# A change to a kernel

A Trainium2 kernel in Tile for eight cores. Each change is traced through the code before it is run; then its result is given, and at the end why.

## The inputs

From the reference program:

~~~python
kernel_name = 'mk_cond_resid_d2_seqx_r8_b22b8f'
~~~

The reference program's inputs, by name, type and shape, before any split over the cores:

~~~text
x: bfloat16 [32, 128, 128]
fside_Bx1x1024x16_0: bfloat16 [32, 1, 128, 16]
cond_1024: bfloat16 [32, 128]
L0_cond_W: bfloat16 [128, 128]
L0_cond_fc_bias: bfloat16 [128]
L1_cond_gate_w: bfloat16 [384, 4]
L1_cond_gate_b: bfloat16 [4]
L1_cond_time_w: bfloat16 [128, 8]
L1_cond_time_b: bfloat16 [8]
L1_cond_ew1: bfloat16 [4, 128, 512]
L1_cond_eb1: bfloat16 [4, 512]
L1_cond_ew2: bfloat16 [4, 512, 128]
L1_cond_eb2: bfloat16 [4, 128]
L1_cond_sw1: bfloat16 [128, 512]
L1_cond_sb1: bfloat16 [512]
L1_cond_sw2: bfloat16 [512, 128]
L1_cond_sb2: bfloat16 [128]
~~~

## The kernel

This version passes the check below.

~~~python
import numpy as np
import ml_dtypes
import concourse.bass as bass
import concourse.tile as tile
from concourse import mybir
from concourse.libnrt import (
    PhysicalAddress,
    get_dma_mask_from_physical,
    logical_to_physical_core_id,
)
ACT = mybir.ActivationFunctionType
OP = mybir.AluOpType
AX = mybir.AxisListType
ENG = mybir.EngineType
BF = mybir.dt.bfloat16
F32 = mybir.dt.float32
U32 = mybir.dt.uint32
B = 4
L = 128
D = 128
E = 4
H = 512
NC = 4
R = 16
T = B * L
LH = 42
W1 = H + NC + 1
WB = W1 + 128
FULL = (3,)
ACT_BIAS = (1, 2)
NEG = -1.0e9
NFULL, NHP, NWP = 128.0, 86.0, 86.0
PAD = -1.0e38
WARM = 4
HF = L // 2
def input_shard_spec():
    core = ("core_a", "core_b", "hbm")
    return {
        "x": (core, None, None),
        "fside_Bx1x1024x16_0": (core, None, None, None),
        "cond_1024": (core, None),
    }
def _token_masks():
    see = np.ones((E, L), np.float32)
    see[1, LH : 2 * LH] = 0.0
    see[2, 0:LH] = 0.0
    see = np.concatenate([see[:, 0::2], see[:, 1::2]], axis=1)
    c = np.zeros((32, NC, L), np.float32)
    for i in range(NC):
        c[i, i, :] = 1.0
    c[4] = NEG * (1.0 - see[1])
    c[5] = NEG * (1.0 - see[2])
    m = np.zeros((32, L), np.float32)
    m[0:E] = see
    m[E] = 1.0
    return np.concatenate([c.reshape(32, NC * L), m], axis=1).astype(ml_dtypes.bfloat16)
def _columns():
    c = np.zeros((128, 2 + E), np.float32)
    c[:, 0] = np.arange(128)
    c[E, 1] = 1.0
    tok = np.concatenate([np.arange(0, L, 2), np.arange(1, L, 2)])
    c[:, 2:] = 1.0
    c[(tok >= LH) & (tok < 2 * LH), 2 + 1] = 0.0
    c[tok < LH, 2 + 2] = 0.0
    return c
def _batch_constants():
    c = np.zeros((5, B, L), np.float32)
    for b in range(B):
        c[b, b, :] = 1.0
    c[4] = 1.0
    return c.reshape(5, B * L).astype(ml_dtypes.bfloat16)
def kernel(tc: tile.TileContext, ins: dict, outs: list) -> None:
    nc = tc.nc
    out = outs[0]
    x, fs, cond = ins["x"], ins["fside_Bx1x1024x16_0"], ins["cond_1024"]
    g = lambda n: ins["L1_cond_" + n]
    cs_d = nc.inline_tensor(_token_masks(), name="token_masks")
    cc_d = nc.inline_tensor(_columns(), name="consts_columns")
    cr_d = nc.inline_tensor(_batch_constants(), name="consts_batch")
    with (
        tc.sbuf_pool(name="w", bufs=1) as wp,
        tc.psum_pool(name="ps", bufs=1) as pp,
    ):
        def S(shape, dt, name):
            return wp.tile(shape, dt, name=name)
        def P(shape, dt, name, tag="big"):
            return pp.tile(shape, dt, name=name, tag=tag, bufs={"big": 4, "a": 3, "small": 1}[tag])
        x_sb = S([128, 4, 128], BF, "x_sb")
        v_sb = S([128, 128], BF, "v_sb")
        v4 = S([128, B, 128], BF, "v4")
        w_sb = S([128, 128], BF, "w_sb")
        ident = S([128, 128], BF, "ident")
        warm = S([128, 512], BF, "warm")
        lh_aug = S([128, 128], BF, "lh_aug")
        rh_aug = S([128, B, L], BF, "rh_aug")
        cst = S([128, H + L], BF, "cst")
        col = S([128, 2 + E], F32, "col")
        eb1p = S([128, E, 128], BF, "eb1p")
        sb1b = S([128, NC], BF, "sb1b")
        sb1 = S([128, NC], F32, "sb1")
        sw1 = S([128, H], BF, "sw1")
        sw2 = S([128, NC, D], BF, "sw2")
        ew1 = S([128, E, WB], BF, "ew1")
        ew2 = S([128, E, H], BF, "ew2")
        bout = S([128, D], BF, "bout")
        gw = S([128, 3, E], BF, "gw")
        gb = S([128, E], BF, "gb")
        tw = S([128, 2 * E], BF, "tw")
        tb1 = S([128, 2 * E], F32, "tb1")
        one8 = S([128, 2 * E], F32, "one8")
        gn = S([128, 3, E], F32, "gn")
        tb = S([128, 2 * E], BF, "tb")
        ones = S([128, 128], F32, "ones")
        one0 = S([128, 128], F32, "one0")
        sft8 = S([128, B, 8], F32, "sft8")
        pgs = S([128, B, 8], F32, "pgs")
        rhf = rh_aug[:].rearrange("q b l -> q (b l)")
        with tc.manual_schedule(engines={ENG.PE, ENG.Activation, ENG.DVE, ENG.Pool, ENG.SP}):
            nc.vector.memset(v4[:], 0.0)
            nc.vector.memset(lh_aug[64:128, :], 0.0)
            nc.vector.memset(warm[:], 0.0)
            nc.vector.memset(v_sb[:, B * R:128], 0.0)
            nc.vector.memset(rhf[64:128, :], 0.0)
            nc.vector.memset(bout[:], 0.0)
            nc.vector.memset(ones[:], 1.0)
            nc.vector.memset(one0[:], 0.0)
            nc.vector.memset(one0[0:1, :], 1.0)
            nc.vector.memset(sft8[:], PAD)
            nc.vector.memset(pgs[:], 0.0)
            nc.vector.memset(cst[32:64, :], 0.0)
            nc.vector.memset(cst[64:128, :], 0.0)
            nc.vector.memset(gn[:, 0, :], 1.0 / NFULL)
            nc.vector.memset(gn[:, 1, :], 1.0 / NHP)
            nc.vector.memset(gn[:, 2, :], 1.0 / NWP)
            nc.vector.memset(one8[:, 0:E], 1.0)
            nc.vector.memset(one8[:, E:2 * E], 0.0)
            nc.gpsimd.memset(ident[:], 1.0)
            nc.gpsimd.affine_select(out=ident[:], in_=ident[:], pattern=[[-1, 128]], compare_op=OP.is_equal,
                                    fill=0.0, base=0, channel_multiplier=1)
            dg = S([128, 2], F32, "dg")
            nc.scalar.activation(dg[:, 0:1], warm[:, 0:1], ACT.Gelu)
            v_diag = bass.AP(v4.tensor, v4[:].offset, [list(v4[:].ap[0]), [128 + R, B], [1, R]])
            nc.sync.dma_start(out=x_sb[:], in_=x[:, :, :].flatten().rearrange("(p j i) -> p j i", p=128, j=4))
            nc.scalar.dma_start(out=w_sb[:], in_=ins["L0_cond_W"][:, :])
            nc.scalar.dma_start(out=tb[:], in_=g("time_b")[:].unsqueeze(0).to_broadcast([128, 2 * E]))
            nc.sync.dma_start(out=v_diag, in_=fs[:, 0, :, :].rearrange("b i r -> i b r"))
            nc.sync.dma_start(out=lh_aug[68:69, :], in_=ins["L0_cond_fc_bias"][:].unsqueeze(0))
            nc.sync.dma_start(out=gw[:], in_=g("gate_w")[:, :].rearrange("(c p) e -> p c e", p=128))
            nc.sync.dma_start(out=sw1[:], in_=g("sw1")[:, :])
            nc.sync.dma_start(out=sb1b[:], in_=g("sb1")[:].rearrange("(p c) -> p c", c=NC))
            nc.sync.dma_start(out=ew1[:, :, H:H + NC], in_=g("eb1")[:, :].rearrange("e (p c) -> p e c", c=NC))
            nc.sync.dma_start(out=sw2[:], in_=g("sw2")[:, :].rearrange("(p c) d -> p c d", c=NC))
            nc.sync.dma_start(out=ew1[:, :, 0:H], in_=g("ew1")[:, :, :].rearrange("e d h -> d e h"))
            nc.sync.dma_start(out=cst[0:32, :], in_=cs_d[:, :])
            nc.sync.dma_start(out=col[:], in_=cc_d[:, :])
            nc.sync.dma_start(out=ew2[:], in_=g("ew2")[:, :, :].rearrange("e (p c) d -> p e (c d)", c=NC))
            nc.gpsimd.dma_start(out=lh_aug[64:68, :], in_=cond[:, :])
            nc.gpsimd.dma_start(out=rhf[64:69, :], in_=cr_d[:, :])
            nc.gpsimd.dma_start(out=tw[:], in_=g("time_w")[:, :])
            nc.gpsimd.dma_start(out=gb[:], in_=g("gate_b")[:].unsqueeze(0).to_broadcast([128, E]))
            wm_ps = P([128, 512], F32, "wm_ps", "a")
            def busy(n, wm_ps=wm_ps):
                nc.tensor.matmul(wm_ps[:, 0:n], warm[:, 0:128], warm[:, 0:n], start=True, stop=True)
            for _ in range(WARM):
                busy(512)
            xT = S([128, T], BF, "xT")
            xTv = xT[:].rearrange("i (b t p h) -> i h t b p", b=B, t=2, h=2)
            xp = [P([128, 2, 128], BF, f"xp{h}") for h in range(2)]
            for j in range(4):
                nc.tensor.transpose(xp[j // 2][:, j % 2, :], x_sb[:, j, :], ident[:])
            nc.vector.tensor_copy(v_sb[:, 0:B * R].rearrange("i (b r) -> i b r", b=B), v_diag)
            for h in range(2):
                bs = slice(2 * h, 2 * h + 2)
                ph = slice(64 * h, 64 * h + 64)
                nc.vector.tensor_copy(xTv[:, 0, :, bs, :], xp[0][:, :, ph].rearrange("i t (b p) -> i t b p", b=2))
                nc.scalar.copy(xTv[:, 1, :, bs, :], xp[1][:, :, ph].rearrange("i t (b p) -> i t b p", b=2))
            sm_ps = P([128, 256], BF, "sm_ps", "a")
            nc.tensor.transpose(sm_ps[:, 128:256], w_sb[:], ident[:])
            nc.tensor.transpose(sm_ps[:, 0:128], v_sb[:], ident[:])
            wT = S([128, 128], BF, "wT")
            busy(256)
            nc.scalar.copy(wT[:], sm_ps[:, 128:256])
            nc.scalar.copy(lh_aug[0:64, :], sm_ps[0:64, 0:128])
            x1T = S([128, T], BF, "x1T")
            sp = P([128, 128], F32, "sp", "small")
            condT = sp[:, 0:4]
            mod_ps = sp[:, 24:24 + 2 * E * B].rearrange("p (b e) -> p b e", b=B)
            lg_ps = sp[:, 56:56 + 8 * B]
            yps = []
            z_ps = [P([128, L], F32, f"z1_ps{b}") for b in range(B)]
            zv = lambda b: z_ps[b][:]
            for b in range(B):
                nc.tensor.matmul(zv(b), v4[:, b, :], xT[:, b * L:(b + 1) * L], start=True, stop=True, skip_group_check=True)
            for b in range(B):
                if b % 2 == 0:
                    nc.vector.tensor_scalar(rh_aug[0:64, b, :], z_ps[b][0:64, :], 1.0 / (L * R), None, OP.mult)
                else:
                    nc.scalar.mul(rh_aug[0:64, b, :], z_ps[b][0:64, :], 1.0 / (L * R))
            for h in range(2):
                y_ps = P([128, 256], F32, f"y_ps{h}", "a")
                nc.tensor.matmul(y_ps[:], wT[:], xT[:, h * 256:(h + 1) * 256], start=True, stop=False)
                yps.append(y_ps)
                if h == 0:
                    nc.tensor.matmul(condT, lh_aug[:], ident[:, 64:68], start=True, stop=True)
            sig = S([128, B], F32, "sig")
            nc.scalar.activation(sig[:], condT, ACT.Tanh, scale=0.5)
            for h in range(2):
                sl = slice(h * 256, (h + 1) * 256)
                nc.tensor.matmul(yps[h][:], lh_aug[:], rhf[:, sl], start=False, stop=True)
            gl = []
            for h in range(2):
                gl.append(S([128, 256], BF, f"gl{h}"))
                nc.scalar.activation(gl[h][:], yps[h][:], ACT.Gelu)
            nc.scalar.activation(dg[:, 1:2], warm[:, 0:1], ACT.Gelu_apprx_tanh)
            nc.scalar.dma_start(out=bout[E:E + 1, :], in_=g("sb2")[:].unsqueeze(0))
            nc.scalar.dma_start(out=bout[0:E, :], in_=g("eb2")[:, :])
            fill_ps = P([128, 512], F32, "fill_ps", "a")
            busy(256, fill_ps)
            G = S([128, E, 4], F32, "G")
            gs = S([128, 3, E], F32, "gs")
            nc.gpsimd.tensor_tensor(gs[:], gw[:], gn[:], OP.mult)
            nc.gpsimd.tensor_tensor(G[:, :, 0:2], gs[:, 1:3, :].rearrange("p c e -> p e c"),
                                    gs[:, 0, :].unsqueeze(2).to_broadcast([128, E, 2]), OP.add)
            nc.gpsimd.tensor_tensor(G[:, :, 2:4], G[:, :, 0:1].to_broadcast([128, E, 2]),
                                    gs[:, 2, :].unsqueeze(2).to_broadcast([128, E, 2]), OP.add)
            nc.gpsimd.tensor_tensor(tb1[:], tb[:], one8[:], OP.add)
            nc.vector.memset(eb1p[:], 0.0)
            nc.vector.memset(eb1p[:, 1, 4:5], 1.0)
            nc.vector.memset(eb1p[:, 2, 5:6], 1.0)
            silu = S([128, B], F32, "silu")
            nc.vector.scalar_tensor_tensor(silu[:], sig[:], 1.0, condT, OP.add, OP.mult)
            pm = S([128, B, 2 * E], F32, "pm")
            nc.vector.scalar_tensor_tensor(pm[:], silu[:].unsqueeze(2).to_broadcast([128, B, 2 * E]), 0.5,
                                           tw[:].unsqueeze(1).to_broadcast([128, B, 2 * E]), OP.mult, OP.mult)
            nc.tensor.matmul(mod_ps.rearrange("p b e -> p (b e)"), ones[:], pm[:].rearrange("p b e -> p (b e)"), start=True, stop=True)
            busy(512, fill_ps)
            nc.gpsimd.tensor_copy(sb1[:], sb1b[:])
            nc.gpsimd.tensor_copy(eb1p[:, :, 0:NC], ew1[:, :, H:H + NC])
            m1 = S([128, B, 2 * E], F32, "m1")
            for h in range(2):
                sl = slice(h * 256, (h + 1) * 256)
                nc.vector.tensor_tensor(x1T[:, sl], gl[h][:], xT[:, sl], OP.add)
            nc.vector.tensor_tensor(m1[:], mod_ps, tb1[:].unsqueeze(1).to_broadcast([128, B, 2 * E]), OP.add)
            segs = S([128, 4, B], F32, "segs")
            gbs = S([128, B, E], F32, "gbs")
            Gs = S([128, B, E, 4], F32, "Gs")
            x1p = x1T[:].rearrange("d (b t q) -> d b t q", b=B, t=2)
            x1s = x1p[:, :, :, 0:HF - 1].rearrange("d b t (s q) -> d b s t q", s=3)
            def segments(h):
                bs = slice(2 * h, 2 * h + 2)
                nc.vector.tensor_reduce(segs[:, 0:3, bs].rearrange("d s b -> d b s"), x1s[:, bs, :, :, :], AX.XY, OP.add)
            segments(0)
            nc.gpsimd.tensor_tensor(Gs[:], G[:].unsqueeze(1).to_broadcast([128, B, E, 4]),
                                    m1[:, :, 0:E].unsqueeze(3).to_broadcast([128, B, E, 4]), OP.mult)
            segments(1)
            nc.gpsimd.tensor_tensor(segs[:, 3, :], x1p[:, :, 0, HF - 1], x1p[:, :, 1, HF - 1], OP.add)
            nc.gpsimd.tensor_tensor(gbs[:], m1[:, :, 0:E], gb[:].unsqueeze(1).to_broadcast([128, B, E]), OP.mult)
            nc.gpsimd.tensor_tensor(sft8[:, :, 0:4], gbs[:], m1[:, :, E:2 * E], OP.add)
            pg = S([128, B, E, 4], F32, "pg")
            nc.vector.tensor_tensor(pg[:], segs[:].rearrange("d s b -> d b s").unsqueeze(2).to_broadcast([128, B, E, 4]), Gs[:], OP.mult)
            nc.vector.tensor_reduce(pgs[:, :, 0:4], pg[:], AX.X, OP.add)
            eb_ps = P([128, E, 128], F32, "eb_ps", "a")
            def bias_columns():
                for e in range(E):
                    nc.tensor.matmul(eb_ps[:, e, :], eb1p[:, e, :], ident[:], start=(e == 0), stop=(e == E - 1), skip_group_check=True)
            banks = [P([128, 4, D], F32, f"acc{i}", "a") for i in range(3)]
            def acc(b, k=0):
                return banks[b % 3][:, 3 if b == 3 else k, :]
            def residual():
                for b in (0, 3, 1, 2):
                    nc.tensor.matmul(acc(b), x1T[:, b * L:(b + 1) * L], ident[:], start=(b != 3), stop=False, skip_group_check=True)
            hs = S([128, NC, T], BF, "hs")
            sw1v = sw1[:].rearrange("d (p c) -> d c p", c=NC)
            def shared1(c):
                h_ps = P([128, T], F32, "h_ps")
                nc.tensor.matmul(h_ps[:], sw1v[:, c, :], x1T[:], start=True, stop=True)
                return h_ps
            def shared_act(c, h_ps):
                nc.scalar.activation(hs[:, c, :], h_ps[:], ACT.Gelu_apprx_tanh, bias=sb1[:, c:c + 1])
            hps = [shared1(c) for c in range(NC - 1)]
            bias_columns()
            nc.tensor.matmul(lg_ps, one0[:], sft8[:].rearrange("p b e -> p (b e)"), start=True, stop=False)
            nc.tensor.matmul(lg_ps, ones[:], pgs[:].rearrange("p b e -> p (b e)"), start=False, stop=True)
            nc.vector.tensor_copy(ew1[:, :, W1:WB], eb_ps[:])
            hps.append(shared1(NC - 1))
            residual()
            for c in range(NC - 1):
                shared_act(c, hps[c])
            z8 = lg_ps.rearrange("p (b e) -> p b e", b=B)
            vmax = S([128, B, 8], F32, "vmax")
            idx = S([128, B, 8], U32, "idx")
            def top(b):
                nc.vector.max(vmax[:, b, :], z8[:, b, :])
            def top_index(b):
                nc.vector.max_index(idx[:, b, :], vmax[:, b, :], z8[:, b, :])
            for b in range(B):
                top(b)
                if b == 2:
                    top_index(0)
            touch = S([128, 2], BF, "touch")
            nc.vector.tensor_copy(touch[:], ew1[:, 0, H - 1:H + 1])
            df = S([128, B, E], F32, "df")
            nc.gpsimd.tensor_tensor(df[:], vmax[:, :, 0:4], vmax[:, :, 0:1].to_broadcast([128, B, E]), OP.subtract)
            nc.gpsimd.tensor_copy(ew1[:, :, H + NC], col[:, 2:2 + E])
            th = S([128, B, E], F32, "th")
            nc.scalar.activation(th[:], df[:], ACT.Tanh, scale=0.5)
            shared_act(NC - 1, hps[NC - 1])
            def shared2(c):
                for b in range(B):
                    nc.tensor.matmul(acc(b), hs[:, c, b * L:(b + 1) * L], sw2[:, c, :], start=False, stop=False, skip_group_check=True)
            why = "max_index over four gate logits followed by -1e38 padding: the top two are below four"
            ew1f = ew1[:].rearrange("d e h -> d (e h)")
            ew2f = ew2[:].rearrange("p e c -> p (e c)")
            w1s, w2s, hp, bsel = {}, {}, {}, {}
            late = {}
            on_act = lambda b, k: k == 1 and b in ACT_BIAS
            def load_index(eng, b0, b1):
                _, vals = nc.values_load_multi_w_load_instructions(
                    idx[0:1, b0:b1, 0:2], engines={eng}, min_val=0, max_val=3, skip_runtime_bounds_check_because=why)
                return {(b, k): vals[2 * (b - b0) + k] for b in range(b0, b1) for k in range(2)}
            def fetch1(b, k):
                n = W1 if on_act(b, k) else WB
                w1s[b, k] = S([128, n], BF, f"w1s{b}{k}")
                nc.vector.tensor_copy(w1s[b, k][:], ew1f[:, bass.ds(ev[b, k] * WB, n)])
                if on_act(b, k):
                    bsel[b, k] = S([128, NC + 1], F32, f"bsel{b}{k}")
                    nc.vector.tensor_copy(bsel[b, k][:], w1s[b, k][:, H:W1])
            def fetch2(b, k):
                w2s[b, k] = S([128, H], BF, f"w2s{b}{k}")
                if b in FULL:
                    nc.vector.tensor_scalar(w2s[b, k][:], ew2f[:, bass.ds(ev[b, k] * H, H)], wk[:, b, k:k + 1], None, OP.mult)
                elif k == 1 and b not in ACT_BIAS:
                    nc.vector.tensor_scalar(w2s[b, k][:], ew2f[:, bass.ds(ev[b, k] * H, H)], ex[:, b, 1:2], None, OP.mult)
                else:
                    nc.gpsimd.tensor_copy(w2s[b, k][:], ew2f[:, bass.ds(pv[b, k] * H, H)])
            wk = S([128, B, 2], F32, "wk")
            oh = S([128, B, 2], F32, "oh")
            wp_ = S([128, B], F32, "wp")
            mrow = S([128, B, L], BF, "mrow")
            def up(b, k):
                p_ps = P([128, NC, L], F32, "p_ps")
                wv = w1s[b, k][:, 0:H].rearrange("d (p c) -> d c p", c=NC)
                if not on_act(b, k):
                    nc.tensor.matmul(p_ps[:].rearrange("p c l -> p (c l)"), w1s[b, k][:, W1:WB], cst[:, 0:H], start=True, stop=False, skip_group_check=True)
                for c in range(NC):
                    nc.tensor.matmul(p_ps[:, c, :], wv[:, c, :], x1T[:, b * L:(b + 1) * L], start=(c == 0 and on_act(b, k)),
                                     stop=(c == NC - 1), skip_group_check=True)
                hp[b, k] = S([128, NC, L], BF, f"hp{b}{k}")
                if b < 3:
                    up_act(b, k, p_ps)
                else:
                    late[b, k] = p_ps
            def up_act(b, k, p_ps):
                if not on_act(b, k):
                    nc.scalar.activation(hp[b, k][:], p_ps[:], ACT.Gelu_apprx_tanh)
                else:
                    for c in range(NC):
                        nc.scalar.activation(hp[b, k][:, c, :], p_ps[:, c, :], ACT.Gelu_apprx_tanh, bias=bsel[b, k][:, c:c + 1])
            def part(b, k):
                return 0 if b in FULL else 2 if on_act(b, k) else 1
            def down(b, k):
                for c in range(NC):
                    nc.tensor.matmul(acc(b, part(b, k)), hp[b, k][:, c, :], w2s[b, k][:, c * D:(c + 1) * D], start=False,
                                     stop=(k == 1 and c == NC - 1), skip_group_check=True)
            def out_bias(b):
                nc.tensor.matmul(acc(b), mrow[:, b, :], bout[:], start=False, stop=False, skip_group_check=True)
            gat = [S([HF, 8, 2 * D], BF, f"gather{b}") for b in range(B)]
            o_sb = [S([HF, 2 * D], BF, f"o_sb{b}") for b in range(B)]
            s_sb = [S([128, D], F32, f"s_sb{b}") for b in range(B)]
            def shared_copy(b):
                nc.scalar.copy(s_sb[b][:], acc(b))
            t_sb = {b: S([128, D], F32, f"t_sb{b}") for b in ACT_BIAS}
            wm = S([128, B], F32, "wm")
            def token_weight(b):
                nc.vector.tensor_tensor(wm[:, b:b + 1], bsel[b, 1][:, NC:NC + 1], wk[:, b, 1:2], OP.mult)
            def half_finish(b):
                nc.vector.scalar_tensor_tensor(t_sb[b][:], acc(b, 1), wk[:, b, 0:1], s_sb[b][:], OP.mult, OP.add)
            def finish(b):
                for t in range(2):
                    ps = slice(t * HF, (t + 1) * HF)
                    dst = o_sb[b][:, t * D:(t + 1) * D]
                    if b in FULL:
                        nc.scalar.copy(dst, acc(b)[ps, :])
                    elif b in ACT_BIAS:
                        nc.vector.scalar_tensor_tensor(dst, acc(b, 2)[ps, :], wm[ps, b:b + 1], t_sb[b][ps, :], OP.mult, OP.add)
                    else:
                        nc.vector.scalar_tensor_tensor(dst, acc(b, 1)[ps, :], wk[ps, b, 0:1], s_sb[b][ps, :], OP.mult, OP.add)
            ev = load_index(ENG.DVE, 0, 1)
            pv = load_index(ENG.Pool, 0, 1)
            shared2(0)
            shared2(1)
            shared2(2)
            fetch1(0, 0)
            for b in range(1, B):
                top_index(b)
            fetch1(0, 1)
            den = S([128, B, E], F32, "den")
            nc.vector.tensor_scalar(den[:], th[:], -1.0, 1.0, OP.mult, OP.add)
            nc.vector.reciprocal(den[:], den[:])
            ex = S([128, B, E], F32, "ex")
            ev.update(load_index(ENG.DVE, 1, B))
            up(0, 0)
            up(0, 1)
            fetch2(0, 0)
            pv.update(load_index(ENG.Pool, 1, B))
            fetch1(1, 0)
            up(1, 0)
            zs = S([128, B], F32, "zs")
            e12 = S([128, B], F32, "e12")
            nc.vector.scalar_tensor_tensor(ex[:], th[:], 1.0, den[:], OP.add, OP.mult)
            fetch1(1, 1)
            up(1, 1)
            shared2(3)
            nc.vector.tensor_reduce(zs[:], ex[:], AX.X, OP.add)
            nc.vector.tensor_tensor(e12[:], ex[:, :, 0], ex[:, :, 1], OP.add)
            fetch2(0, 1)
            nc.vector.scalar_tensor_tensor(zs[:], zs[:], 1e-8, e12[:], OP.mult, OP.add)
            fetch2(1, 0)
            fetch2(1, 1)
            fetch2(2, 0)
            fetch1(2, 0)
            nc.vector.reciprocal(zs[:], zs[:])
            down(0, 0)
            up(2, 0)
            fetch1(2, 1)
            nc.vector.tensor_tensor(wk[:], ex[:, :, 0:2], zs[:].unsqueeze(2).to_broadcast([128, B, 2]), OP.mult)
            down(0, 1)
            up(2, 1)
            fetch1(3, 0)
            nc.vector.scalar_tensor_tensor(oh[:], idx[:, :, 0:2], col[:, 0:1], wk[:], OP.is_equal, OP.mult)
            token_weight(1)
            token_weight(2)
            nc.vector.scalar_tensor_tensor(wp_[:], oh[:, :, 0], col[:, 1:2], oh[:, :, 1], OP.add, OP.add)
            for b0 in (0, 2):
                nc.gpsimd.tensor_tensor(mrow[:, b0:b0 + 2, :], cst[:, H:H + L].unsqueeze(1).to_broadcast([128, 2, L]),
                                        wp_[:, b0:b0 + 2].unsqueeze(2).to_broadcast([128, 2, L]), OP.mult)
            fetch2(2, 1)
            down(1, 0)
            up(3, 0)
            fetch1(3, 1)
            fetch2(3, 0)
            out_bias(0)
            out_bias(1)
            down(1, 1)
            up(3, 1)
            fetch2(3, 1)
            out_bias(2)
            out_bias(3)
            shared_copy(0)
            up_act(3, 0, late[3, 0])
            for b in (1, 2):
                shared_copy(b)
            up_act(3, 1, late[3, 1])
            finish(0)
            down(2, 0)
            half_finish(1)
            finish(1)
            half_finish(2)
            down(2, 1)
            finish(2)
            down(3, 0)
            down(3, 1)
            finish(3)
        phys_of = {n4: [logical_to_physical_core_id(lg, n4, trn_type="TRN2") for lg in range(128)] for n4 in (0, 1)}
        outw = out[:, :, :].rearrange("(r b) (q t) d -> b q r (t d)", b=B, t=2)
        gats = [gat[b][:] for b in range(B)]
        with tc.collective(replica_groups=[list(range(8))], shared_outs=gats, sems=B) as cc:
            for arm in tc.SwitchCoreId([ENG.Pool, ENG.SP]):
                ph = phys_of[arm.node_id_4 & 1]
                rank = arm.logical % 8
                lg0 = arm.logical % 128
                root = ph[lg0 - rank]
                mask = lambda r: get_dma_mask_from_physical(ph[lg0 - rank + r], root)
                if rank == 0:
                    total = sum(mask(r).bit_count() for r in range(1, 8))
                    cc.wait_entry_barrier(synchronizes=gats)
                    for b in range(B):
                        nc.gpsimd.dma_start(out=outw[b, :, 0, :], in_=o_sb[b][:])
                    for b in range(B):
                        cc.wait_inc(cc.sems[b], total, acquire=[gats[b]])
                        nc.sync.dma_start(out=outw[b, :, 1:8, :], in_=gat[b][:, 1:8, :])
                else:
                    pa = PhysicalAddress.from_phys(root)
                    for b in range(B):
                        cc.remote_dma(gat[b][:, rank, :], o_sb[b][:], remote_sem=cc.sems[b],
                                      pid=pa.pnc, routing_id=pa.rid, dma_engine_mask=mask(rank))
~~~

## The check

Each version is built for the chip and then run in the instruction-level simulator with its race detector on. The run must end, and the outputs must be finite and agree with the reference within bounds. A version can fail by a data race, a semaphore race, a deadlock, NaN or inf, wrong values, a read of memory that it has not written, or a refusal by the build. The simulator fills memory that was never written with NaN and refuses most reads of bytes that still belong to an earlier tile. Tile gives a tile its slot at its first write; tiles of one tag take their slots in the order in which the code first writes them, while other ready work may be reordered; a deadlock over slots is found when the kernel is built.

## Change 1, to the kernel above

~~~diff
--- before.py
+++ after.py
@@ -24,9 +24,8 @@
 R = 16
 T = B * L
 LH = 42
-W1 = H + NC + 1
+W1 = H + 2 * NC
 WB = W1 + 128
-FULL = (3,)
 ACT_BIAS = (1, 2)
 NEG = -1.0e9
 NFULL, NHP, NWP = 128.0, 86.0, 86.0
@@ -300,8 +299,8 @@
             touch = S([128, 2], BF, "touch")
             nc.vector.tensor_copy(touch[:], ew1[:, 0, H - 1:H + 1])
             df = S([128, B, E], F32, "df")
+            nc.gpsimd.tensor_copy(ew1[:, :, H + NC:W1], col[:, 2:2 + E].unsqueeze(2).to_broadcast([128, E, NC]))
             nc.gpsimd.tensor_tensor(df[:], vmax[:, :, 0:4], vmax[:, :, 0:1].to_broadcast([128, B, E]), OP.subtract)
-            nc.gpsimd.tensor_copy(ew1[:, :, H + NC], col[:, 2:2 + E])
             th = S([128, B, E], F32, "th")
             nc.scalar.activation(th[:], df[:], ACT.Tanh, scale=0.5)
             shared_act(NC - 1, hps[NC - 1])
@@ -312,7 +311,6 @@
             ew1f = ew1[:].rearrange("d e h -> d (e h)")
             ew2f = ew2[:].rearrange("p e c -> p (e c)")
             w1s, w2s, hp, bsel = {}, {}, {}, {}
-            late = {}
             on_act = lambda b, k: k == 1 and b in ACT_BIAS
             def load_index(eng, b0, b1):
                 _, vals = nc.values_load_multi_w_load_instructions(
@@ -324,15 +322,13 @@
                 nc.vector.tensor_copy(w1s[b, k][:], ew1f[:, bass.ds(ev[b, k] * WB, n)])
                 if on_act(b, k):
                     bsel[b, k] = S([128, NC + 1], F32, f"bsel{b}{k}")
-                    nc.vector.tensor_copy(bsel[b, k][:], w1s[b, k][:, H:W1])
-            def fetch2(b, k):
+                    nc.vector.tensor_copy(bsel[b, k][:], w1s[b, k][:, H:H + NC + 1])
+            def fetch2(b, k, eng=None):
                 w2s[b, k] = S([128, H], BF, f"w2s{b}{k}")
-                if b in FULL:
+                if eng is nc.gpsimd:
+                    eng.tensor_tensor(w2s[b, k][:], ew2f[:, bass.ds(pv[b, k] * H, H)], wk[:, b, k:k + 1].to_broadcast([128, H]), OP.mult)
+                else:
                     nc.vector.tensor_scalar(w2s[b, k][:], ew2f[:, bass.ds(ev[b, k] * H, H)], wk[:, b, k:k + 1], None, OP.mult)
-                elif k == 1 and b not in ACT_BIAS:
-                    nc.vector.tensor_scalar(w2s[b, k][:], ew2f[:, bass.ds(ev[b, k] * H, H)], ex[:, b, 1:2], None, OP.mult)
-                else:
-                    nc.gpsimd.tensor_copy(w2s[b, k][:], ew2f[:, bass.ds(pv[b, k] * H, H)])
             wk = S([128, B, 2], F32, "wk")
             oh = S([128, B, 2], F32, "oh")
             wp_ = S([128, B], F32, "wp")
@@ -346,45 +342,32 @@
                     nc.tensor.matmul(p_ps[:, c, :], wv[:, c, :], x1T[:, b * L:(b + 1) * L], start=(c == 0 and on_act(b, k)),
                                      stop=(c == NC - 1), skip_group_check=True)
                 hp[b, k] = S([128, NC, L], BF, f"hp{b}{k}")
-                if b < 3:
-                    up_act(b, k, p_ps)
-                else:
-                    late[b, k] = p_ps
-            def up_act(b, k, p_ps):
                 if not on_act(b, k):
                     nc.scalar.activation(hp[b, k][:], p_ps[:], ACT.Gelu_apprx_tanh)
                 else:
                     for c in range(NC):
                         nc.scalar.activation(hp[b, k][:, c, :], p_ps[:, c, :], ACT.Gelu_apprx_tanh, bias=bsel[b, k][:, c:c + 1])
-            def part(b, k):
-                return 0 if b in FULL else 2 if on_act(b, k) else 1
             def down(b, k):
                 for c in range(NC):
-                    nc.tensor.matmul(acc(b, part(b, k)), hp[b, k][:, c, :], w2s[b, k][:, c * D:(c + 1) * D], start=False,
+                    nc.tensor.matmul(acc(b, int(on_act(b, k))), hp[b, k][:, c, :], w2s[b, k][:, c * D:(c + 1) * D], start=False,
                                      stop=(k == 1 and c == NC - 1), skip_group_check=True)
             def out_bias(b):
                 nc.tensor.matmul(acc(b), mrow[:, b, :], bout[:], start=False, stop=False, skip_group_check=True)
             gat = [S([HF, 8, 2 * D], BF, f"gather{b}") for b in range(B)]
             o_sb = [S([HF, 2 * D], BF, f"o_sb{b}") for b in range(B)]
-            s_sb = [S([128, D], F32, f"s_sb{b}") for b in range(B)]
-            def shared_copy(b):
-                nc.scalar.copy(s_sb[b][:], acc(b))
             t_sb = {b: S([128, D], F32, f"t_sb{b}") for b in ACT_BIAS}
-            wm = S([128, B], F32, "wm")
-            def token_weight(b):
-                nc.vector.tensor_tensor(wm[:, b:b + 1], bsel[b, 1][:, NC:NC + 1], wk[:, b, 1:2], OP.mult)
-            def half_finish(b):
-                nc.vector.scalar_tensor_tensor(t_sb[b][:], acc(b, 1), wk[:, b, 0:1], s_sb[b][:], OP.mult, OP.add)
-            def finish(b):
+            def finish(b, eng):
+                if b in ACT_BIAS:
+                    nc.scalar.copy(t_sb[b][:], acc(b))
                 for t in range(2):
                     ps = slice(t * HF, (t + 1) * HF)
                     dst = o_sb[b][:, t * D:(t + 1) * D]
-                    if b in FULL:
+                    if b in ACT_BIAS:
+                        nc.vector.scalar_tensor_tensor(dst, acc(b, 1)[ps, :], bsel[b, 1][ps, NC:NC + 1], t_sb[b][ps, :], OP.mult, OP.add)
+                    elif eng is nc.scalar:
                         nc.scalar.copy(dst, acc(b)[ps, :])
-                    elif b in ACT_BIAS:
-                        nc.vector.scalar_tensor_tensor(dst, acc(b, 2)[ps, :], wm[ps, b:b + 1], t_sb[b][ps, :], OP.mult, OP.add)
                     else:
-                        nc.vector.scalar_tensor_tensor(dst, acc(b, 1)[ps, :], wk[ps, b, 0:1], s_sb[b][ps, :], OP.mult, OP.add)
+                        nc.vector.tensor_copy(dst, acc(b)[ps, :])
             ev = load_index(ENG.DVE, 0, 1)
             pv = load_index(ENG.Pool, 0, 1)
             shared2(0)
@@ -401,7 +384,6 @@
             ev.update(load_index(ENG.DVE, 1, B))
             up(0, 0)
             up(0, 1)
-            fetch2(0, 0)
             pv.update(load_index(ENG.Pool, 1, B))
             fetch1(1, 0)
             up(1, 0)
@@ -413,54 +395,46 @@
             shared2(3)
             nc.vector.tensor_reduce(zs[:], ex[:], AX.X, OP.add)
             nc.vector.tensor_tensor(e12[:], ex[:, :, 0], ex[:, :, 1], OP.add)
+            fetch1(2, 0)
+            up(2, 0)
+            nc.vector.scalar_tensor_tensor(zs[:], zs[:], 1e-8, e12[:], OP.mult, OP.add)
+            fetch1(2, 1)
+            up(2, 1)
+            nc.vector.reciprocal(zs[:], zs[:])
+            fetch1(3, 0)
+            nc.vector.tensor_tensor(wk[:], ex[:, :, 0:2], zs[:].unsqueeze(2).to_broadcast([128, B, 2]), OP.mult)
+            fetch1(3, 1)
+            fetch2(0, 0)
+            nc.vector.scalar_tensor_tensor(oh[:], idx[:, :, 0:2], col[:, 0:1], wk[:], OP.is_equal, OP.mult)
             fetch2(0, 1)
-            nc.vector.scalar_tensor_tensor(zs[:], zs[:], 1e-8, e12[:], OP.mult, OP.add)
-            fetch2(1, 0)
-            fetch2(1, 1)
-            fetch2(2, 0)
-            fetch1(2, 0)
-            nc.vector.reciprocal(zs[:], zs[:])
-            down(0, 0)
-            up(2, 0)
-            fetch1(2, 1)
-            nc.vector.tensor_tensor(wk[:], ex[:, :, 0:2], zs[:].unsqueeze(2).to_broadcast([128, B, 2]), OP.mult)
-            down(0, 1)
-            up(2, 1)
-            fetch1(3, 0)
-            nc.vector.scalar_tensor_tensor(oh[:], idx[:, :, 0:2], col[:, 0:1], wk[:], OP.is_equal, OP.mult)
-            token_weight(1)
-            token_weight(2)
             nc.vector.scalar_tensor_tensor(wp_[:], oh[:, :, 0], col[:, 1:2], oh[:, :, 1], OP.add, OP.add)
+            fetch2(2, 1, nc.gpsimd)
             for b0 in (0, 2):
                 nc.gpsimd.tensor_tensor(mrow[:, b0:b0 + 2, :], cst[:, H:H + L].unsqueeze(1).to_broadcast([128, 2, L]),
                                         wp_[:, b0:b0 + 2].unsqueeze(2).to_broadcast([128, 2, L]), OP.mult)
-            fetch2(2, 1)
+            fetch2(1, 0)
+            fetch2(1, 1)
+            down(0, 0)
+            up(3, 0)
+            down(0, 1)
             down(1, 0)
-            up(3, 0)
-            fetch1(3, 1)
+            fetch2(2, 0)
+            up(3, 1)
+            out_bias(0)
             fetch2(3, 0)
-            out_bias(0)
             out_bias(1)
             down(1, 1)
-            up(3, 1)
+            finish(0, nc.vector)
             fetch2(3, 1)
+            finish(1, None)
             out_bias(2)
+            down(2, 0)
+            down(2, 1)
+            finish(2, None)
             out_bias(3)
-            shared_copy(0)
-            up_act(3, 0, late[3, 0])
-            for b in (1, 2):
-                shared_copy(b)
-            up_act(3, 1, late[3, 1])
-            finish(0)
-            down(2, 0)
-            half_finish(1)
-            finish(1)
-            half_finish(2)
-            down(2, 1)
-            finish(2)
             down(3, 0)
             down(3, 1)
-            finish(3)
+            finish(3, nc.scalar)
         phys_of = {n4: [logical_to_physical_core_id(lg, n4, trn_type="TRN2") for lg in range(128)] for n4 in (0, 1)}
         outw = out[:, :, :].rearrange("(r b) (q t) d -> b q r (t d)", b=B, t=2)
         gats = [gat[b][:] for b in range(B)]
~~~

### Trace

**Step 1. The hunks in order.**
- `W1 = H + 2 * NC`: W1 goes 517 to 520 and WB 645 to 648. `FULL` is gone. This touches `ew1`, `w1s` and every offset using WB.
- The Pool write of the mask columns covers `H + NC:W1` (four columns) and precedes `df`.
- `late` is dropped.
- `bsel` reads `H:H + NC + 1`. `fetch2` always scales by `wk`, on DVE, or on Pool through `pv`.
- `up` issues its activations inline. `part` goes, so `down` targets `acc(b, int(on_act(b, k)))`. `s_sb`, `shared_copy`, `wm`, `token_weight` and `half_finish` go. `finish` takes an engine.
- `fetch2(0, 0)` leaves its early place.
- The tail is reordered: all `fetch1` before the `fetch2` calls, and new places for `down`, `out_bias` and `finish`.

**Step 2. Widths.** Are all 648 columns of each `ew1` row written before a whole-row read? Columns 0:512 come from the `ew1` DMA, 512:516 from the `eb1` DMA, 516:520 from the Pool copy and 520:648 from `nc.vector.tensor_copy(ew1[:, :, W1:WB], eb_ps[:])`, whose source is [128, 4, 128]. The Pool source `col[:, 2:2 + E].unsqueeze(2).to_broadcast([128, E, NC])` is [128, 4, 4], matching the destination. All four writes precede `fetch1(0, 0)` in code, and Tile orders the dynamic read after them. For expert 3 the offset is 1944, and 1944 + 648 = 2592 = 4*648, inside the row. For an on_act fetch, 1944 + 520 also fits. `bsel` takes 512:517 of a 520-wide tile into [128, 5], and its column NC is column 516, the mask. `up` slices 520:648 only when `not on_act`, where `n = WB`. The widths agree.

**Step 3. Mask copy moved ahead of `df`.** Both are on Pool. The copy needs only `col` (a DMA), and `df` needs `vmax`. Neither reads the other's output. `touch` reads columns 511 and 512, which the copy does not write. Closed.

**Step 4. Removed names.** `FULL`, `late`, `part`, `wm`, `s_sb`, `shared_copy`, `token_weight` and `half_finish` have no remaining call in the new tail: their lines are all in the removed parts. `ex` still feeds `zs`, `e12` and `wk`.

**Step 5. Is `wk` written before each `fetch2`?** DVE order is zs reduce, e12, fetch1(2,0), zs update, fetch1(2,1), reciprocal, fetch1(3,0), `wk`, fetch1(3,1), fetch2(0,0). So `wk` precedes all uses. On Pool, `fetch2(2, 1, nc.gpsimd)` follows `wk` in code across engines and Tile supplies the wait. Its index is `pv[2, 1]`, given by `pv.update(load_index(ENG.Pool, 1, B))`. Its operands are SBUF only: a BF slice of 512 and an F32 [128, 1] broadcast to [128, 512]. The `mrow` multiply has the same dtype mixture and shape kind on that engine, and no PSUM is involved. If `eng is nc.gpsimd` compared false, the DVE branch would compute the same product. No fault here.

**Step 6. Accumulator banks.** `acc` is `banks[b % 3][:, 3 if b == 3 else k, :]`, each bank [128, 4, 128] F32, 2048 bytes. By b: 0 uses bank 0 column 0; 3 uses bank 0 column 3; 1 uses bank 1 columns 0 and 1; 2 uses bank 2 columns 0 and 1. Is column 1 of bank 1 safe with `start=False`? Residual for b = 1 has start=True, which by the Trainium skill's PSUM page clears the bits of the whole bank over the written quadrants. It writes only column 0, so the first `down(1, 1)` matmul overwrites in column 1 and the next three add. In bank 0, residual runs 0 then 3, the latter with start=False, so neither group clears the other later.

**Step 7. An accumulation after a stop.** `down(0, 1)` ends with stop=True on `acc(0)`, and `out_bias(0)` comes later with start=False on the same columns. Does the bias overwrite the sum? The PSUM page states that last_mm behaves like flag 0, with bits staying set until the next first_mm over that bank. So the bias adds, and the call has `skip_group_check=True`. Conversely `acc(1)` column 0 is read without any stop, its last matmul being `out_bias(1)`; on hardware a synchronised read in mid-group is allowed by that page, and every matmul into that column has `skip_group_check=True`. This is the place with least margin.

**Step 8. The arithmetic.** b = 0: residual, four shared2 parts, two downs scaled by wk and the bias, all in column 0; `finish(0, nc.vector)` copies it. All precede it in code. b = 1: column 0 holds residual, shared2, bias and down(1,0); column 1 holds wk-weighted down(1,1). The result is column 1 times mask plus `t_sb`. Formerly the mask was multiplied by wk in `wm`; now wk sits in `w2s` once. No doubling and no omission. b = 2 is alike, its (2,1) weighted on Pool. b = 3 has both downs weighted, into column 3. The routed weights are rounded to bf16 after scaling, a small relative error that b = 3 already carried.

**Step 9. Slots and cycles.** "big" has four slots. After the four `h_ps` come eight `p_ps`. up(0,0) takes h_ps 0's slot, freed by shared_act(0); up(1,1) needs shared_act(3), which is ahead on ACT. up(2,0) needs act(0,0), up(3,0) act(1,0) and up(3,1) act(1,1). act(1,1) needs `bsel[1,1]` from fetch1(1,1), ahead on DVE with no PE wait behind it. PE at `down(0, 0)` needs fetch2(0,0) and act(0,0). DVE first waits for late PE work in `finish(0)`, needing out_bias(0), hence up(3,1), down(1,0) and mrow. Those need fetch1(3,1), fetch2(1,0), wp_ and Pool's fetch2(2,1), all before `finish(0)` on DVE or dependent on such work. fetch2(3,1) follows `finish(0)`, and only down(3,1) needs it. fetch2(1,1) precedes too, so down(1,1) and then `finish(1)` proceed. ACT's `t_sb` copies follow all activations. The waits run one way.

**Step 10. Bank sharing between engines.** `finish(0)` reads bank 0 on DVE; PE next writes bank 0 in `out_bias(3)`, later in code, in the same tile, so Tile's bank tracking makes PE wait. In `finish(1)` the ACT copy and the DVE read of bank 1 are serialised likewise, and DVE also waits for `t_sb`. `finish(3, nc.scalar)` is the last access to bank 0.

**Step 11. Operands in `finish`.** Each `scalar_tensor_tensor` has one PSUM tensor, one SBUF tensor `t_sb[b][ps, :]`, and F32 scalar `bsel[b, 1][ps, NC:NC + 1]` starting in the same quadrant as `t_sb`. Output is bf16 SBUF partitions 0:64, both halves of `o_sb` written for every b. SBUF shrinks with `s_sb` gone; `ew1` grows 24 bytes a partition and `w1s` slightly.

**Step 12. Weighing.** No fault was found. The riskiest new access is `out_bias(0)` accumulating after the stop of `down(0, 1)`, closed by `start=False` with `skip_group_check=True` and the last_mm rule. A remaining unknown is the builder's register budget on DVE, with more dynamic `ev` slices; the printed lines do not show a limit. The forecast is a pass.

Verdict before the run: it passes the check (chance of passing: 87 in 100).

### Result

The version passed the check.

## Why change 1 passed

A near version read memory that it had not written, or went out of bounds:

~~~text
concourse.bass_interp.WorkerFailure: Worker process crashed during simulation: 1 (exit code 1), 2 (exit code 1), 3 (exit code 1), 4 (exit code 1), 5 (exit code 1), 6 (exit code 1), 7 (exit code 1), 8 (exit code 1)
Worker 1 raised RuntimeError: Attempt to read data for sbuf tensor ew1_115 (id: 21) accessed memory that's partially uninitialized
(The other workers' errors are in this exception's `raised`, and on stderr.)
~~~

From that version to this one:

~~~diff
--- before.py
+++ after.py
@@ -300,5 +300,5 @@
             nc.vector.tensor_copy(touch[:], ew1[:, 0, H - 1:H + 1])
             df = S([128, B, E], F32, "df")
-            nc.gpsimd.tensor_copy(ew1[:, :, H + NC], col[:, 2:2 + E])
+            nc.gpsimd.tensor_copy(ew1[:, :, H + NC:W1], col[:, 2:2 + E].unsqueeze(2).to_broadcast([128, E, NC]))
             nc.gpsimd.tensor_tensor(df[:], vmax[:, :, 0:4], vmax[:, :, 0:1].to_broadcast([128, B, E]), OP.subtract)
             th = S([128, B, E], F32, "th")
~~~

Change 1 widens `W1` from 517 to 520, so each expert's row of `ew1` gains columns 517 to 519. The reads widen with it: `fetch1` copies `n = W1 if on_act(b, k) else WB`, that is 520 or 648 columns starting at `ev[b, k] * WB`. Four writers must therefore cover the whole row. The two DMAs fill 0:512 and 512:516, the copy from `eb_ps` fills 520:648, and the Pool copy to `ew1[:, :, H + NC:W1]` fills 516:520. These tile the row exactly, before `fetch1(0, 0)`.

The near version shows what the last of these prevents. Its `ew1[:, :, H + NC]` writes column 516 alone, leaving 517:520 unwritten in all four rows. The message reports a read of `ew1_115` as "partially uninitialized". It names no instruction; the likely reader is `fetch1(0, 0)`, since `touch` takes only columns 511 and 512. The deciding rule is the check's: a version can fail by a read of memory that it has not written. The later lines use only `0:H`, `H:H + NC + 1` and `W1:WB` of `w1s`, so the three extra columns feed no arithmetic; they still had to be written. In the kernel before the change, `W1 = H + NC + 1` left no such gap.

On a chip. No chip run of this version is shown, and a pass in the simulator leaves that open.

The trace in hindsight. Step 2 decided it: it listed the four writers, 0:512, 512:516, 516:520 and 520:648, against reads of 648 and 520 columns, and the near version fails in exactly that place. Step 12 ranked `out_bias(0)` after the stop of `down(0, 1)` as the riskiest access instead; the pass shows the simulator accepts that order, and the near run says nothing about it. The pass also settles the doubt of step 12 about DVE registers: the build accepted the additional `ev` slices.

To carry over. When a row is padded to a new width and read whole, add up the columns its writers cover against the widest read, the padding that no arithmetic uses included.
